# Per-block loads on the sync queue split into a layer-0 part and a high-rotation part, with the high rotations issued one block later

A Trainium2 kernel in raw Bass, reviewed for correctness before it was run.

## The reference

~~~python
import numpy as np
import jax
import jax.numpy as jnp
def _softmax(x, axis=-1):
    return jax.nn.softmax(x, axis=axis)
def _gelu(x):
    return jax.nn.gelu(x, approximate=True)
def _silu(x):
    return jax.nn.silu(x)
def _sigmoid(x):
    return jax.nn.sigmoid(x)
def _layernorm(x, axis=-1, eps=1e-05):
    m = jnp.mean(x, axis=axis, keepdims=True)
    v = jnp.var(x, axis=axis, keepdims=True)
    return (x - m) / jnp.sqrt(v + eps)
def _scatter_add(tgt, idx, src, axis=0):
    return tgt.at[idx].add(src)
def _segment_sum(src, seg, n):
    return jax.ops.segment_sum(src, seg, n)
kernel_name = 'mk_dlrm_tower_d1_rec_r8_5099cc'
def setup_inputs(seed: int=0):
    np.random.seed(seed)
    _w = jnp.asarray
    def _rec_inputs():
        import jax
        import jax.numpy as jnp
        _tk = jax.random.key(seed)
        dense_ctx = jax.random.normal(jax.random.fold_in(_tk, 190), (1024, 16), jnp.float32)
        ids = jnp.stack([jax.random.randint(jax.random.fold_in(_tk, 200 + f), (1024,), 0, v, jnp.int32) for f, v in enumerate([125000, 125000, 125000, 1250, 1000, 1000, 12500, 12500, 1000, 12500, 1000, 1250, 12500, 1250, 1000, 1250, 1000, 12500, 12500, 12500, 12500, 1250, 1000, 1000, 1250, 1000, 1250, 1000, 1250, 1250, 1000, 1000])], axis=1)
        tbl_0 = 0.05 * jax.random.normal(jax.random.fold_in(_tk, 500 + 0), (125000, 64), jnp.float32)
        tbl_1 = 0.05 * jax.random.normal(jax.random.fold_in(_tk, 500 + 1), (125000, 64), jnp.float32)
        tbl_2 = 0.05 * jax.random.normal(jax.random.fold_in(_tk, 500 + 2), (125000, 64), jnp.float32)
        tbl_3 = 0.05 * jax.random.normal(jax.random.fold_in(_tk, 500 + 3), (1250, 64), jnp.float32)
        tbl_4 = 0.05 * jax.random.normal(jax.random.fold_in(_tk, 500 + 4), (1000, 64), jnp.float32)
        tbl_5 = 0.05 * jax.random.normal(jax.random.fold_in(_tk, 500 + 5), (1000, 64), jnp.float32)
        tbl_6 = 0.05 * jax.random.normal(jax.random.fold_in(_tk, 500 + 6), (12500, 64), jnp.float32)
        tbl_7 = 0.05 * jax.random.normal(jax.random.fold_in(_tk, 500 + 7), (12500, 64), jnp.float32)
        tbl_8 = 0.05 * jax.random.normal(jax.random.fold_in(_tk, 500 + 8), (1000, 64), jnp.float32)
        tbl_9 = 0.05 * jax.random.normal(jax.random.fold_in(_tk, 500 + 9), (12500, 64), jnp.float32)
        tbl_10 = 0.05 * jax.random.normal(jax.random.fold_in(_tk, 500 + 10), (1000, 64), jnp.float32)
        tbl_11 = 0.05 * jax.random.normal(jax.random.fold_in(_tk, 500 + 11), (1250, 64), jnp.float32)
        tbl_12 = 0.05 * jax.random.normal(jax.random.fold_in(_tk, 500 + 12), (12500, 64), jnp.float32)
        tbl_13 = 0.05 * jax.random.normal(jax.random.fold_in(_tk, 500 + 13), (1250, 64), jnp.float32)
        tbl_14 = 0.05 * jax.random.normal(jax.random.fold_in(_tk, 500 + 14), (1000, 64), jnp.float32)
        tbl_15 = 0.05 * jax.random.normal(jax.random.fold_in(_tk, 500 + 15), (1250, 64), jnp.float32)
        tbl_16 = 0.05 * jax.random.normal(jax.random.fold_in(_tk, 500 + 16), (1000, 64), jnp.float32)
        tbl_17 = 0.05 * jax.random.normal(jax.random.fold_in(_tk, 500 + 17), (12500, 64), jnp.float32)
        tbl_18 = 0.05 * jax.random.normal(jax.random.fold_in(_tk, 500 + 18), (12500, 64), jnp.float32)
        tbl_19 = 0.05 * jax.random.normal(jax.random.fold_in(_tk, 500 + 19), (12500, 64), jnp.float32)
        tbl_20 = 0.05 * jax.random.normal(jax.random.fold_in(_tk, 500 + 20), (12500, 64), jnp.float32)
        tbl_21 = 0.05 * jax.random.normal(jax.random.fold_in(_tk, 500 + 21), (1250, 64), jnp.float32)
        tbl_22 = 0.05 * jax.random.normal(jax.random.fold_in(_tk, 500 + 22), (1000, 64), jnp.float32)
        tbl_23 = 0.05 * jax.random.normal(jax.random.fold_in(_tk, 500 + 23), (1000, 64), jnp.float32)
        tbl_24 = 0.05 * jax.random.normal(jax.random.fold_in(_tk, 500 + 24), (1250, 64), jnp.float32)
        tbl_25 = 0.05 * jax.random.normal(jax.random.fold_in(_tk, 500 + 25), (1000, 64), jnp.float32)
        tbl_26 = 0.05 * jax.random.normal(jax.random.fold_in(_tk, 500 + 26), (1250, 64), jnp.float32)
        tbl_27 = 0.05 * jax.random.normal(jax.random.fold_in(_tk, 500 + 27), (1000, 64), jnp.float32)
        tbl_28 = 0.05 * jax.random.normal(jax.random.fold_in(_tk, 500 + 28), (1250, 64), jnp.float32)
        tbl_29 = 0.05 * jax.random.normal(jax.random.fold_in(_tk, 500 + 29), (1250, 64), jnp.float32)
        tbl_30 = 0.05 * jax.random.normal(jax.random.fold_in(_tk, 500 + 30), (1000, 64), jnp.float32)
        tbl_31 = 0.05 * jax.random.normal(jax.random.fold_in(_tk, 500 + 31), (1000, 64), jnp.float32)
        _rk = jax.random.fold_in(_tk, 7)
        W_top1 = 0.0693375 * jax.random.normal(jax.random.fold_in(_tk, 801), (208, 512), jnp.float32)
        W_top2 = 0.0441942 * jax.random.normal(jax.random.fold_in(_tk, 802), (512, 256), jnp.float32)
        W_top3 = 0.0625 * jax.random.normal(jax.random.fold_in(_tk, 803), (256, 1), jnp.float32)
        b_top1 = jnp.zeros((512,), jnp.float32)
        b_top2 = jnp.zeros((256,), jnp.float32)
        return (dense_ctx, ids, tbl_0, tbl_1, tbl_2, tbl_3, tbl_4, tbl_5, tbl_6, tbl_7, tbl_8, tbl_9, tbl_10, tbl_11, tbl_12, tbl_13, tbl_14, tbl_15, tbl_16, tbl_17, tbl_18, tbl_19, tbl_20, tbl_21, tbl_22, tbl_23, tbl_24, tbl_25, tbl_26, tbl_27, tbl_28, tbl_29, tbl_30, tbl_31, W_top1, b_top1, W_top2, b_top2, W_top3)
    dense_ctx, ids, tbl_0, tbl_1, tbl_2, tbl_3, tbl_4, tbl_5, tbl_6, tbl_7, tbl_8, tbl_9, tbl_10, tbl_11, tbl_12, tbl_13, tbl_14, tbl_15, tbl_16, tbl_17, tbl_18, tbl_19, tbl_20, tbl_21, tbl_22, tbl_23, tbl_24, tbl_25, tbl_26, tbl_27, tbl_28, tbl_29, tbl_30, tbl_31, W_top1, b_top1, W_top2, b_top2, W_top3 = _rec_inputs()
    def _L0_rec_setup():
        import jax, jax.numpy as jnp
        import numpy as np
        B, F_SIZE, DIM = (256, 32, 64)
        LAYER_SIZES = (128, 128)
        def _cin_forward(inputs, Ws, bs):
            batch, _, dim = inputs.shape
            x0 = inputs
            h = inputs
            finals = []
            n_layers = len(Ws)
            for i in range(n_layers):
                H = h.shape[1]
                M = x0.shape[1]
                z = jnp.einsum('bhd,bmd->bhmd', h, x0).reshape(batch, H * M, dim)
                out = jnp.einsum('bcd,oc->bod', z, Ws[i]) + bs[i][None, :, None]
                out = jax.nn.relu(out)
                size = Ws[i].shape[0]
                if i != n_layers - 1:
                    h = out[:, :size // 2, :]
                    finals.append(out[:, size // 2:, :])
                else:
                    finals.append(out)
            result = jnp.concatenate(finals, axis=1)
            return jnp.sum(result, axis=-1)
        key = jax.random.key(seed)
        k1, k2, k3 = jax.random.split(key, 3)
        inputs = jax.random.normal(k1, (B, F_SIZE, DIM), dtype=jnp.float32)
        W0 = jax.random.normal(k2, (128, F_SIZE * F_SIZE), dtype=jnp.float32) * 0.03
        b0 = jnp.zeros((128,), dtype=jnp.float32)
        W1 = jax.random.normal(k3, (128, 64 * F_SIZE), dtype=jnp.float32) * 0.03
        b1 = jnp.zeros((128,), dtype=jnp.float32)
        return {'inputs': inputs, 'W0': W0, 'b0': b0, 'W1': W1, 'b1': b1}
    _L0_rec_all = _L0_rec_setup()
    _L0_rec_in = {k: v for k, v in _L0_rec_all.items() if k in ('W0', 'b0', 'W1', 'b1')}
    del _L0_rec_all
    return {'dense_ctx': dense_ctx, 'ids': ids, 'tbl_0': tbl_0, 'tbl_1': tbl_1, 'tbl_2': tbl_2, 'tbl_3': tbl_3, 'tbl_4': tbl_4, 'tbl_5': tbl_5, 'tbl_6': tbl_6, 'tbl_7': tbl_7, 'tbl_8': tbl_8, 'tbl_9': tbl_9, 'tbl_10': tbl_10, 'tbl_11': tbl_11, 'tbl_12': tbl_12, 'tbl_13': tbl_13, 'tbl_14': tbl_14, 'tbl_15': tbl_15, 'tbl_16': tbl_16, 'tbl_17': tbl_17, 'tbl_18': tbl_18, 'tbl_19': tbl_19, 'tbl_20': tbl_20, 'tbl_21': tbl_21, 'tbl_22': tbl_22, 'tbl_23': tbl_23, 'tbl_24': tbl_24, 'tbl_25': tbl_25, 'tbl_26': tbl_26, 'tbl_27': tbl_27, 'tbl_28': tbl_28, 'tbl_29': tbl_29, 'tbl_30': tbl_30, 'tbl_31': tbl_31, 'W_top1': W_top1, 'b_top1': b_top1, 'W_top2': W_top2, 'b_top2': b_top2, 'W_top3': W_top3, 'L0_rec_W0': _L0_rec_in['W0'], 'L0_rec_b0': _L0_rec_in['b0'], 'L0_rec_W1': _L0_rec_in['W1'], 'L0_rec_b1': _L0_rec_in['b1']}
def reference(dense_ctx, ids, tbl_0, tbl_1, tbl_2, tbl_3, tbl_4, tbl_5, tbl_6, tbl_7, tbl_8, tbl_9, tbl_10, tbl_11, tbl_12, tbl_13, tbl_14, tbl_15, tbl_16, tbl_17, tbl_18, tbl_19, tbl_20, tbl_21, tbl_22, tbl_23, tbl_24, tbl_25, tbl_26, tbl_27, tbl_28, tbl_29, tbl_30, tbl_31, W_top1, b_top1, W_top2, b_top2, W_top3, L0_rec_W0, L0_rec_b0, L0_rec_W1, L0_rec_b1):
    import jax
    import jax.numpy as jnp
    def _L0_rec_ref(inputs, W0, b0, W1, b1):
        import jax, jax.numpy as jnp
        import numpy as np
        B, F_SIZE, DIM = (256, 32, 64)
        LAYER_SIZES = (128, 128)
        def _cin_forward(inputs, Ws, bs):
            batch, _, dim = inputs.shape
            x0 = inputs
            h = inputs
            finals = []
            n_layers = len(Ws)
            for i in range(n_layers):
                H = h.shape[1]
                M = x0.shape[1]
                z = jnp.einsum('bhd,bmd->bhmd', h, x0).reshape(batch, H * M, dim)
                out = jnp.einsum('bcd,oc->bod', z, Ws[i]) + bs[i][None, :, None]
                out = jax.nn.relu(out)
                size = Ws[i].shape[0]
                if i != n_layers - 1:
                    h = out[:, :size // 2, :]
                    finals.append(out[:, size // 2:, :])
                else:
                    finals.append(out)
            result = jnp.concatenate(finals, axis=1)
            return jnp.sum(result, axis=-1)
        return _cin_forward(inputs, (W0, W1), (b0, b1))
    e = jnp.stack([tbl_0[ids[:, 0]], tbl_1[ids[:, 1]], tbl_2[ids[:, 2]], tbl_3[ids[:, 3]], tbl_4[ids[:, 4]], tbl_5[ids[:, 5]], tbl_6[ids[:, 6]], tbl_7[ids[:, 7]], tbl_8[ids[:, 8]], tbl_9[ids[:, 9]], tbl_10[ids[:, 10]], tbl_11[ids[:, 11]], tbl_12[ids[:, 12]], tbl_13[ids[:, 13]], tbl_14[ids[:, 14]], tbl_15[ids[:, 15]], tbl_16[ids[:, 16]], tbl_17[ids[:, 17]], tbl_18[ids[:, 18]], tbl_19[ids[:, 19]], tbl_20[ids[:, 20]], tbl_21[ids[:, 21]], tbl_22[ids[:, 22]], tbl_23[ids[:, 23]], tbl_24[ids[:, 24]], tbl_25[ids[:, 25]], tbl_26[ids[:, 26]], tbl_27[ids[:, 27]], tbl_28[ids[:, 28]], tbl_29[ids[:, 29]], tbl_30[ids[:, 30]], tbl_31[ids[:, 31]]], axis=1)
    z = _L0_rec_ref(e, L0_rec_W0, L0_rec_b0, L0_rec_W1, L0_rec_b1)
    z = z.reshape(z.shape[0], -1)
    h = jnp.concatenate([z, dense_ctx], axis=1)
    h = jnp.maximum(h @ W_top1 + b_top1, 0.0)
    h = jnp.maximum(h @ W_top2 + b_top2, 0.0)
    y = h @ W_top3
    return y
_drawn_inputs = setup_inputs
def setup_inputs(seed=0):
    import zlib
    import numpy as np
    out = dict(_drawn_inputs(seed))
    spreads = {'b_top1': (0.0, 2.0),
     'b_top2': (0.0, 2.0),
     'L0_rec_b0': (0.0, 0.1),
     'L0_rec_b1': (0.0, 0.568)}
    factors = {'tbl_0': 8.0,
     'tbl_1': 8.0,
     'tbl_2': 8.0,
     'tbl_3': 8.0,
     'tbl_4': 8.0,
     'tbl_5': 8.0,
     'tbl_6': 8.0,
     'tbl_7': 8.0,
     'tbl_8': 8.0,
     'tbl_9': 8.0,
     'tbl_10': 8.0,
     'tbl_11': 8.0,
     'tbl_12': 8.0,
     'tbl_13': 8.0,
     'tbl_14': 8.0,
     'tbl_15': 8.0,
     'tbl_16': 8.0,
     'tbl_17': 8.0,
     'tbl_18': 8.0,
     'tbl_19': 8.0,
     'tbl_20': 8.0,
     'tbl_21': 8.0,
     'tbl_22': 8.0,
     'tbl_23': 8.0,
     'tbl_24': 8.0,
     'tbl_25': 8.0,
     'tbl_26': 8.0,
     'tbl_27': 8.0,
     'tbl_28': 8.0,
     'tbl_29': 8.0,
     'tbl_30': 8.0,
     'tbl_31': 8.0,
     'L0_rec_W0': 8.0,
     'L0_rec_W1': 7.693,
     'dense_ctx': 8.0}
    for name, (base, spread) in spreads.items():
        noise = np.random.default_rng([zlib.crc32(name.encode()), seed]).standard_normal(out[name].shape)
        drawn = base * np.exp(spread * noise) if base else spread * noise
        out[name] = jnp.asarray(drawn.astype(out[name].dtype))
    for name, factor in factors.items():
        out[name] = (out[name] * factor).astype(out[name].dtype)
    return out
~~~

## The kernel before

This version passed the check below.

~~~python
import numpy as np
import concourse.bass as bass
from concourse import mybir
from contextlib import ExitStack
F32 = mybir.dt.float32
I32 = mybir.dt.int32
ALU = mybir.AluOpType
ACT = mybir.ActivationFunctionType
AX = mybir.AxisListType
P = 128
BATCH, FIELDS, DIM, DENSE = 1024, 32, 64, 16
OUT = 128
HID = OUT // 2
QUADS = P // FIELDS
ROWS = 16
COLS = ROWS * DIM
BLOCKS = BATCH // ROWS
BANK = 512
HALVES = COLS // BANK
ROTS = FIELDS // QUADS
L0_FULL = ROTS // 2
LOW = ROTS // 2
LEFT = FIELDS // 2
HBLKS = HID // FIELDS
PAIR = 2
assert PAIR == HBLKS == HALVES
L0_STEPS = LOW // PAIR
L1_STEPS = ROTS
STEPS = L0_STEPS + L1_STEPS
RING = 4
SPLIT = (1, 5)
NS = len(SPLIT)
L1_ORDER = [k + 1 if k in SPLIT else k - 1 if k - 1 in SPLIT else k for k in range(L1_STEPS)]
F32R = mybir.dt.float32r
TILES = BATCH // P
TILE_BLOCKS = P // ROWS
PITCH = BATCH * DIM + 1024
H1, H2 = 512, 256
C1, C2 = H1 // P, H2 // P
MN = BATCH // BANK
def l0_base(n):
    return L0_STEPS + (n - 1) * STEPS
def l1_base(n):
    return n * STEPS + 2 * L0_STEPS
def l1_used(n, k):
    return l1_base(n) + L1_ORDER.index(k) + 1
def is_first(n):
    return isinstance(n, int) and n == 0
LAST = BLOCKS - 1
LAST_BASE = l1_base(LAST) - L0_STEPS
L1_SLOT = [l1_base(b) % RING for b in range(2)]
assert 2 * STEPS % RING == 0
def cin_mlp(nc, ids, dense_t, w0_first, w0_second, w0l_first, w0l_second, w1, b0, b1, w_top1, b_top1, w_top2, b_top2, w_top3,
            tables, y):
    ctx = ExitStack()
    with ctx:
        def sb(name, shape, dt=F32):
            return ctx.enter_context(nc.sbuf_tensor(name, shape, dt))
        def pb(name, shape):
            return ctx.enter_context(nc.psum_tensor(name, shape, F32))
        def sem(name):
            return ctx.enter_context(nc.semaphore(name))
        fields_dram = nc.dram_tensor("fields_dram", (2 * FIELDS, PITCH), F32).ap()
        idx = [sb(f"idx{b}", [P, FIELDS], I32) for b in range(2)]
        emb = [sb(f"emb{b}", [P, FIELDS * DIM]) for b in range(2)]
        rot_low = [sb(f"rot_low{b}", [P, LOW, COLS]) for b in range(2)]
        rot_high = sb("rot_high", [P, ROTS - LOW, COLS])
        xrep = sb("xrep", [P, COLS])
        hrep = [sb(f"hrep{b}", [P, HBLKS, COLS]) for b in range(2)]
        prod = [sb(f"prod{r}", [P, PAIR, COLS]) for r in range(RING)]
        relu0 = sb("relu0", [P, COLS])
        relu1 = sb("relu1", [P, COLS])
        zh = [sb(f"zh{u}", [P, PAIR, COLS], F32R) for u in range(NS)]
        zl = [sb(f"zl{u}", [P, PAIR, COLS], F32R) for u in range(NS)]
        left_x = sb("left_x", [P, BANK])
        left_y = sb("left_y", [P, BANK])
        left_z = sb("left_z", [P, BANK])
        left_parts = sb("left_parts", [P, BANK], F32R)
        w0_sb = sb("w0_sb", [P, LOW, OUT])
        w0b_sb = sb("w0b_sb", [P, LOW, OUT])
        w0l_sb = sb("w0l_sb", [P, HALVES, OUT])
        w0lb_sb = sb("w0lb_sb", [P, HALVES, OUT])
        w0l_parts = sb("w0l_parts", [P, HALVES, OUT], F32R)
        w1h = sb("w1h", [P, NS * HBLKS, OUT], F32R)
        w1l = sb("w1l", [P, NS * HBLKS, OUT], F32R)
        w1_sb = sb("w1_sb", [P, L1_STEPS * HBLKS, OUT])
        b0_sb = sb("b0_sb", [P, 1])
        b1_sb = sb("b1_sb", [P, 1])
        wt1_sb = sb("wt1_sb", [P, 2, H1])
        bt1_sb = sb("bt1_sb", [P, C1])
        wt2_sb = sb("wt2_sb", [P, C1, H2])
        bt2_sb = sb("bt2_sb", [P, C2])
        wt3_sb = sb("wt3_sb", [P, C2])
        feat0 = sb("feat0", [P, BATCH])
        feat1 = sb("feat1", [P, BATCH])
        y_sb = sb("y_sb", [1, BATCH])
        h1_sb = [prod[c // PAIR][:, c % PAIR, :] for c in range(C1)]
        h2_sb = hrep[0]
        out0 = pb("out0", [P, COLS])
        out1 = pb("out1", [P, COLS])
        mlp_ps = pb("mlp_ps", [P, 2 * COLS])
        banks = [mlp_ps[:, j * BANK:(j + 1) * BANK] for j in range(4)] + \
                [out0[:, j * BANK:(j + 1) * BANK] for j in range(2)] + \
                [out1[:, j * BANK:(j + 1) * BANK] for j in range(2)]
        idx_loaded = [sem(f"idx_loaded{b}") for b in range(2)]
        gathered = [sem(f"gathered{b}") for b in range(2)]
        tile_started = sem("tile_started")
        scratch_written = sem("scratch_written")
        xrep_loaded = sem("xrep_loaded")
        left_loaded = sem("left_loaded")
        rot_low_loaded = [[sem(f"rot_low_loaded{b}_{k}") for k in range(LOW)] for b in range(2)]
        rot_high_loaded = [sem(f"rot_high_loaded{k}") for k in range(ROTS - LOW)]
        w0_loaded = sem("w0_loaded")
        w1_loaded = sem("w1_loaded")
        bias_loaded = sem("bias_loaded")
        top_loaded = sem("top_loaded")
        w0_folded = sem("w0_folded")
        w0l_rounded = sem("w0l_rounded")
        w0l_split = sem("w0l_split")
        w1_rounded = sem("w1_rounded")
        w1_split = sem("w1_split")
        zeroed = sem("zeroed")
        prod_made = sem("prod_made")
        prod_used = sem("prod_used")
        split_rounded = sem("split_rounded")
        split_made = sem("split_made")
        split_used = sem("split_used")
        left_made = sem("left_made")
        left_rounded = sem("left_rounded")
        left_split = sem("left_split")
        left_used = sem("left_used")
        relu0_made = sem("relu0_made")
        relu1_made = sem("relu1_made")
        hrep_made = sem("hrep_made")
        sum0_made = sem("sum0_made")
        sum1_made = sem("sum1_made")
        h1_done = sem("h1_done")
        h1_made = sem("h1_made")
        h2_done = sem("h2_done")
        h2_made = sem("h2_made")
        y_done = sem("y_done")
        y_made = sem("y_made")
        y_stored = sem("y_stored")
        block = ctx.enter_context(nc.Block())
        @block.gpsimd
        def _(pool):
            def gather(t, b, nth):
                pool.dma_start(idx[b][:, :], ids[bass.ds(t * P, P), :]).then_inc(idx_loaded[b], 16)
                pool.wait_ge(idx_loaded[b], nth * 16)
                pool.sem_inc(tile_started, 1)
                for f in range(FIELDS):
                    pool.indirect_dma_start(
                        out=emb[b][:, f * DIM:(f + 1) * DIM], out_offset=None, in_=tables[f],
                        in_offset=bass.IndirectOffsetOnAxis(ap=idx[b][:, f:f + 1], axis=0),
                    ).then_inc(gathered[b], 16)
            pool.memset(feat0[:, :], 0.0).then_inc(zeroed, 1)
            for t in range(2):
                gather(t, t, 1)
            with pool.Fori(1, TILES // 2) as pair:
                for b in range(2):
                    pool.wait_ge(scratch_written, (pair * 2 + (b - 1)) * 32)
                    gather(pair * 2 + b, b, pair + 1)
        @block.sync
        def _(sp):
            def write_scratch(t, b, nth):
                sp.wait_ge(gathered[b], nth * (16 * FIELDS))
                for c in range(2):
                    sp.dma_start(
                        fields_dram[c * FIELDS:(c + 1) * FIELDS, bass.ds(t * (P * DIM), P * DIM)].rearrange(
                            "f (p d) -> p f d", d=DIM),
                        emb[b][:, :].rearrange("p (f d) -> p f d", d=DIM)).then_inc(scratch_written, 16)
            def load_block(n, b, first=False):
                cols = bass.ds(n * COLS, COLS)
                fresh = first and b == 0
                if not fresh:
                    sp.wait_ge(left_made, n)
                for tile, row in ((left_x, 0), (left_y, LEFT)):
                    for q in range(QUADS):
                        sp.dma_start(tile[q * FIELDS:(q + 1) * FIELDS, :],
                                     fields_dram[row:row + LEFT, cols].rearrange("i (h c) -> h i c", h=HALVES)
                                     ).then_inc(left_loaded, 16)
                if not fresh:
                    sp.wait_ge(prod_made, L0_STEPS if first else l0_base(n - 1) + L0_STEPS)
                for q in range(QUADS):
                    sp.dma_start(xrep[q * FIELDS:(q + 1) * FIELDS, :],
                                 fields_dram[0:FIELDS, cols]).then_inc(xrep_loaded, 16)
                for k in range(ROTS):
                    if k < LOW and not first:
                        sp.wait_ge(prod_made, l1_base(n - 2) + k + 1)
                    if k >= LOW and not fresh:
                        sp.wait_ge(prod_made, l1_base(n - 1) + k + 1)
                    for q in range(QUADS):
                        r, part = k * QUADS + q, slice(q * FIELDS, (q + 1) * FIELDS)
                        tile = rot_low[b][part, k, :] if k < LOW else rot_high[part, k - LOW, :]
                        loaded = rot_low_loaded[b][k] if k < LOW else rot_high_loaded[k - LOW]
                        sp.dma_start(tile, fields_dram[r:r + FIELDS, cols]).then_inc(loaded, 16)
            def load_pair(pair):
                for b in range(2):
                    load_block(pair * 2 + b, b)
            write_scratch(0, 0, 1)
            sp.wait_ge(scratch_written, 32)
            for n in range(2):
                load_block(n, n, first=True)
            TP = TILE_BLOCKS // 2
            def tile(t, b, nth):
                with sp.Fori(1, TP - 1) as j:
                    load_pair(t * TP + j)
                write_scratch(t + 1, b, nth)
                load_pair(t * TP + (TP - 1))
                sp.wait_ge(scratch_written, (t + 2) * 32)
                load_pair(t * TP + TP)
            with sp.Fori(0, (TILES - 2) // 2) as u:
                tile(u * 2, 1, u + 1)
                tile(u * 2 + 1, 0, u + 2)
            tile(TILES - 2, 1, TILES // 2)
            with sp.Fori((TILES - 1) * TP + 1, TILES * TP) as j:
                load_pair(j)
            sp.wait_ge(y_made, MN)
            sp.dma_start(y.rearrange("b o -> o b"), y_sb[0:1, :]).then_inc(y_stored, 16)
            sp.wait_ge(y_stored, 16)
        @block.scalar
        def _(act):
            act.dma_start(w0_sb[:, :, :], w0_first).then_inc(w0_loaded, 16)
            act.dma_start(w0b_sb[:, :, :], w0_second).then_inc(w0_loaded, 16)
            act.dma_start(w0l_sb[:, :, :], w0l_first).then_inc(w0_loaded, 16)
            act.dma_start(w0lb_sb[:, :, :], w0l_second).then_inc(w0_loaded, 16)
            act.dma_start(b0_sb[:, :], b0).then_inc(bias_loaded, 16)
            act.dma_start(b1_sb[:, :], b1).then_inc(bias_loaded, 16)
            act.dma_start(w1_sb[:, :, :], w1).then_inc(w1_loaded, 16)
            act.wait_ge(zeroed, 1)
            act.dma_start(feat0[0:DENSE, :], dense_t).then_inc(top_loaded, 16)
            act.dma_start(wt1_sb[:, :, :], w_top1).then_inc(top_loaded, 16)
            act.dma_start(bt1_sb[:, :], b_top1).then_inc(top_loaded, 16)
            act.dma_start(wt2_sb[:, :, :], w_top2).then_inc(top_loaded, 16)
            act.dma_start(bt2_sb[:, :], b_top2).then_inc(top_loaded, 16)
            act.dma_start(wt3_sb[:, :], w_top3).then_inc(top_loaded, 16)
            def finish_l0(n, b):
                act.wait_ge(left_used, n + 1)
                if not is_first(n):
                    act.wait_ge(sum0_made, n)
                act.activation(relu0[HID:P, :], out0[HID:P, :], ACT.Relu,
                               bias=b0_sb[HID:P, :]).then_inc(relu0_made, 1)
                if not is_first(n) and not is_first(n - 1):
                    act.wait_ge(prod_made, l1_base(n - 2) + L1_STEPS)
                for j in range(HBLKS):
                    for q in range(QUADS):
                        h = slice(j * FIELDS, (j + 1) * FIELDS)
                        act.activation(hrep[b][q * FIELDS:(q + 1) * FIELDS, j, :], out0[h, :], ACT.Relu,
                                       bias=b0_sb[h, :]).then_inc(hrep_made, 1)
            def finish_l1(n, base=None):
                base = l1_base(n) if base is None else base
                act.wait_ge(prod_used, base + L1_STEPS)
                if not is_first(n):
                    act.wait_ge(sum1_made, n)
                act.activation(relu1[:, :], out1[:, :], ACT.Relu, bias=b1_sb[:, :]).then_inc(relu1_made, 1)
            def round_left(n):
                act.wait_ge(left_made, n + 1)
                if not is_first(n):
                    act.wait_ge(left_used, n)
                act.activation(left_parts[:, :], left_z[:, :], ACT.Copy).then_inc(left_rounded, 1)
            def round_split(n, u, b, slot, base=None):
                base = l1_base(n) if base is None else base
                act.wait_ge(prod_made, base + SPLIT[u] + 1)
                if not is_first(n):
                    act.wait_ge(prod_used, l1_used(n - 1, SPLIT[u]))
                act.activation(zh[u][:, :, :], prod[(slot + SPLIT[u]) % RING][:, :, :],
                               ACT.Copy).then_inc(split_rounded, 1)
            def period(n, b):
                round_left(n + 1)
                if not is_first(n):
                    finish_l1(n - 1)
                round_split(n, 0, b, L1_SLOT[b])
                finish_l0(n + 1, 1 - b)
                round_split(n, 1, b, L1_SLOT[b])
            act.wait_ge(w0_folded, 4)
            act.activation(w0l_parts[:, :, :], w0l_sb[:, :, :], ACT.Copy).then_inc(w0l_rounded, 1)
            act.wait_ge(w1_loaded, 16)
            for u in range(NS):
                act.activation(w1h[:, u * HBLKS:(u + 1) * HBLKS, :],
                               w1_sb[:, SPLIT[u] * HBLKS:(SPLIT[u] + 1) * HBLKS, :], ACT.Copy).then_inc(w1_rounded, 1)
            act.wait_ge(bias_loaded, 32)
            round_left(0)
            finish_l0(0, 0)
            for n in range(3):
                period(n, n % 2)
            with act.Fori(1, BLOCKS // 2 - 1) as i:
                period(i * 2 + 1, 1)
                period(i * 2 + 2, 0)
            finish_l1(LAST - 1)
            for u in range(NS):
                round_split(LAST, u, LAST % 2, LAST_BASE % RING, LAST_BASE)
            finish_l1(LAST, LAST_BASE)
            act.wait_ge(top_loaded, 96)
            for j in range(C1 * MN):
                c, half = j // MN, j % MN
                act.wait_ge(h1_done, j + 1)
                act.activation(h1_sb[c][:, half * BANK:(half + 1) * BANK], banks[j], ACT.Relu,
                               bias=bt1_sb[:, c:c + 1]).then_inc(h1_made, 1)
            for j in range(C2 * MN):
                c, half = j // MN, j % MN
                act.wait_ge(h2_done, j + 1)
                act.activation(h2_sb[:, c, half * BANK:(half + 1) * BANK], banks[j], ACT.Relu,
                               bias=bt2_sb[:, c:c + 1]).then_inc(h2_made, 1)
            for half in range(MN):
                act.wait_ge(y_done, half + 1)
                act.activation(y_sb[0:1, half * BANK:(half + 1) * BANK], banks[C2 * MN + half][0:1, :],
                               ACT.Copy).then_inc(y_made, 1)
        @block.vector
        def _(dve):
            dve.wait_ge(w0_loaded, 64)
            for rows, k in ((slice(FIELDS, HID), slice(0, 1)), (slice(HID, P), slice(0, 1)), (slice(0, P), slice(1, LOW))):
                nc.vector.tensor_tensor(w0_sb[rows, k, :], w0_sb[rows, k, :], w0b_sb[rows, k, :],
                                        ALU.add).then_inc(w0_folded, 1)
            nc.vector.tensor_tensor(w0l_sb[:, :, :], w0l_sb[:, :, :], w0lb_sb[:, :, :], ALU.add).then_inc(w0_folded, 1)
            dve.wait_ge(w0l_rounded, 1)
            for q in (1, 3):
                rows = slice(q * FIELDS, (q + 1) * FIELDS)
                nc.vector.tensor_tensor(w0l_parts[rows, :, :], w0l_sb[rows, :, :],
                                        w0l_parts[rows, :, :].bitcast(F32), ALU.subtract).then_inc(w0l_split, 1)
            for u in range(NS):
                dve.wait_ge(w1_rounded, u + 1)
                nc.vector.tensor_tensor(w1l[:, u * HBLKS:(u + 1) * HBLKS, :],
                                        w1_sb[:, SPLIT[u] * HBLKS:(SPLIT[u] + 1) * HBLKS, :],
                                        w1h[:, u * HBLKS:(u + 1) * HBLKS, :].bitcast(F32),
                                        ALU.subtract).then_inc(w1_split, 1)
            def twice(ap):
                return ap.unsqueeze(1).broadcast_to([P, PAIR, COLS])
            def product(slot, in0, in1):
                nc.vector.tensor_tensor(prod[slot % RING][:, :, :], in0, in1, ALU.mult).then_inc(prod_made, 1)
            def wait_l1_freed(n, k):
                if k in SPLIT:
                    dve.wait_ge(split_made, n * NS + SPLIT.index(k) + 1)
                else:
                    dve.wait_ge(prod_used, l1_used(n, k))
            def products_l0(n, b, slot, nth, before=None):
                dve.wait_ge(left_loaded, (n + 1) * (2 * 16 * QUADS))
                if not is_first(n):
                    dve.wait_ge(left_split, n)
                nc.vector.tensor_tensor(left_z[:, :], left_x[:, :], left_y[:, :], ALU.mult).then_inc(left_made, 1)
                dve.wait_ge(xrep_loaded, (n + 1) * (16 * QUADS))
                for t in range(L0_STEPS):
                    for k in range(t * PAIR, (t + 1) * PAIR):
                        dve.wait_ge(rot_low_loaded[b][k], nth * (16 * QUADS))
                    if before is not None:
                        wait_l1_freed(before, L1_STEPS - RING + t)
                    product(slot + t, twice(xrep[:, :]), rot_low[b][:, t * PAIR:(t + 1) * PAIR, :])
                    if t == 0:
                        dve.wait_ge(left_rounded, n + 1)
                        nc.vector.tensor_tensor(left_parts[HID:P, :], left_z[HID:P, :],
                                                left_parts[HID:P, :].bitcast(F32), ALU.subtract).then_inc(left_split, 1)
            def split(n, u, slot):
                dve.wait_ge(split_rounded, n * NS + u + 1)
                nc.vector.tensor_tensor(zl[u][:, :, :], prod[(slot + SPLIT[u]) % RING][:, :, :],
                                        zh[u][:, :, :].bitcast(F32), ALU.subtract).then_inc(split_made, 1)
            def products_l1(n, b, slot, base, l0_steps=L0_STEPS):
                dve.wait_ge(hrep_made, (n + 1) * (HBLKS * QUADS))
                for k in range(L1_STEPS):
                    if k >= LOW:
                        dve.wait_ge(rot_high_loaded[k - LOW], (n + 1) * (16 * QUADS))
                    if k >= RING:
                        if k - RING in SPLIT:
                            dve.wait_ge(split_made, n * NS + SPLIT.index(k - RING) + 1)
                        else:
                            dve.wait_ge(prod_used, base + L1_ORDER.index(k - RING) + 1)
                    elif k >= RING - l0_steps:
                        dve.wait_ge(prod_used, base - l0_steps + k - (RING - l0_steps) + 1)
                    elif is_first(n):
                        dve.wait_ge(prod_used, base - RING + k + 1)
                    else:
                        wait_l1_freed(n - 1, L1_STEPS - RING + l0_steps + k)
                    product(slot + k, hrep[b][:, :, :],
                            twice(rot_low[b][:, k, :] if k < LOW else rot_high[:, k - LOW, :]))
                    if k - 1 in SPLIT:
                        split(n, SPLIT.index(k - 1), slot)
                    if k == 2 and not is_first(n):
                        sum_l1(n - 1)
            def sum_l0(n):
                dve.wait_ge(relu0_made, n + 1)
                nc.vector.tensor_reduce(feat0[HID:P, bass.ds(n * ROWS, ROWS)],
                                        relu0[HID:P, :].rearrange("p (r d) -> p r d", d=DIM),
                                        AX.X, ALU.add).then_inc(sum0_made, 1)
            def sum_l1(n):
                dve.wait_ge(relu1_made, n + 1)
                nc.vector.tensor_reduce(feat1[:, bass.ds(n * ROWS, ROWS)],
                                        relu1[:, :].rearrange("p (r d) -> p r d", d=DIM),
                                        AX.X, ALU.add).then_inc(sum1_made, 1)
            def period(n, b, nth_next):
                products_l0(n + 1, 1 - b, L1_SLOT[b] - L0_STEPS, nth_next, None if is_first(n) else n - 1)
                sum_l0(n)
                products_l1(n, b, L1_SLOT[b], l1_base(n))
            dve.wait_ge(zeroed, 1)
            products_l0(0, 0, 0, 1)
            period(0, 0, 1)
            with dve.Fori(0, BLOCKS // 2 - 1) as i:
                period(i * 2 + 1, 1, i + 2)
                period(i * 2 + 2, 0, i + 2)
            sum_l0(LAST)
            products_l1(LAST, LAST % 2, LAST_BASE, LAST_BASE, 0)
            sum_l1(LAST)
        @block.tensor
        def _(pe):
            def step(slot, s, w, out, start, stop):
                pe.wait_ge(prod_made, s + 1)
                for j in range(PAIR):
                    for half in range(HALVES):
                        c = slice(half * BANK, (half + 1) * BANK)
                        mm = nc.tensor.matmul(out[:, c], w[:, j, :], prod[slot % RING][:, j, c],
                                              start=start and j == 0, stop=stop and j == PAIR - 1)
                mm.then_inc(prod_used, 1)
            def matmuls_l0(n, s, slot):
                if not is_first(n):
                    pe.wait_ge(relu0_made, n)
                    pe.wait_ge(hrep_made, n * (HBLKS * QUADS))
                for t in range(L0_STEPS):
                    step(slot + t, s + t, w0_sb[:, t * PAIR:(t + 1) * PAIR, :], out0, t == 0, False)
                pe.wait_ge(left_split, n + 1)
                for half in range(HALVES):
                    mm = nc.tensor.matmul(out0[:, half * BANK:(half + 1) * BANK], w0l_parts[:, half, :],
                                          left_parts[:, :], start=False, stop=True)
                mm.then_inc(left_used, 1)
            def matmuls_l1(n, s, slot):
                if not is_first(n):
                    pe.wait_ge(relu1_made, n)
                for at, k in enumerate(L1_ORDER):
                    start, stop = at == 0, at == L1_STEPS - 1
                    if k not in SPLIT:
                        step(slot + k, s + k, w1_sb[:, k * HBLKS:(k + 1) * HBLKS, :], out1, start, stop)
                        continue
                    u = SPLIT.index(k)
                    pe.wait_ge(split_made, n * NS + u + 1)
                    for j in range(HBLKS):
                        for w, z in ((w1h, zh[u]), (w1l, zh[u]), (w1h, zl[u])):
                            for half in range(HALVES):
                                c = slice(half * BANK, (half + 1) * BANK)
                                mm = nc.tensor.matmul(out1[:, c], w[:, u * HBLKS + j, :], z[:, j, c],
                                                      start=False, stop=False)
                    mm.then_inc(prod_used, 1)
            def period(n, b):
                matmuls_l0(n + 1, l0_base(n + 1), L1_SLOT[b] - L0_STEPS)
                matmuls_l1(n, l1_base(n), L1_SLOT[b])
            pe.wait_ge(w0_folded, 4)
            pe.wait_ge(w0l_split, 2)
            matmuls_l0(0, 0, 0)
            pe.wait_ge(w1_split, NS)
            period(0, 0)
            with pe.Fori(0, BLOCKS // 2 - 1) as i:
                period(i * 2 + 1, 1)
                period(i * 2 + 2, 0)
            matmuls_l1(LAST, LAST_BASE, LAST_BASE)
            pe.wait_ge(top_loaded, 96)
            pe.wait_ge(sum0_made, BLOCKS)
            pe.wait_ge(sum1_made, BLOCKS)
            for c in range(C1):
                for half in range(MN):
                    cols = slice(half * BANK, (half + 1) * BANK)
                    for k, feat in enumerate((feat0, feat1)):
                        mm = nc.tensor.matmul(banks[c * MN + half], wt1_sb[:, k, c * P:(c + 1) * P], feat[:, cols],
                                              start=k == 0, stop=k == 1)
                    mm.then_inc(h1_done, 1)
            pe.wait_ge(h1_made, C1 * MN)
            for c in range(C2):
                for half in range(MN):
                    cols = slice(half * BANK, (half + 1) * BANK)
                    for k in range(C1):
                        mm = nc.tensor.matmul(banks[c * MN + half], wt2_sb[:, k, c * P:(c + 1) * P],
                                              h1_sb[k][:, cols], start=k == 0, stop=k == C1 - 1)
                    mm.then_inc(h2_done, 1)
            pe.wait_ge(h2_made, C2 * MN)
            for half in range(MN):
                cols = slice(half * BANK, (half + 1) * BANK)
                for k in range(C2):
                    mm = nc.tensor.matmul(banks[C2 * MN + half][0:1, :], wt3_sb[:, k:k + 1], h2_sb[:, k, cols],
                                          start=k == 0, stop=k == C2 - 1)
                mm.then_inc(y_done, 1)
def lay_out(inputs):
    a = {name: np.asarray(v) for name, v in inputs.items()}
    i = np.arange(FIELDS)
    w0 = a["L0_rec_W0"].reshape(OUT, FIELDS, FIELDS)
    w1 = a["L0_rec_W1"].reshape(OUT, HID, FIELDS)
    first = np.stack([w0[:, i, (i + r) % FIELDS].T for r in range(LEFT + 1)])
    second = np.stack([w0[:, (i + r) % FIELDS, i].T for r in range(LEFT + 1)])
    w1r = np.stack([np.stack([w1[:, j * FIELDS + i, (i + r) % FIELDS].T for j in range(HBLKS)])
                    for r in range(FIELDS)])
    full = lambda w: w[:LEFT].reshape(LOW, P, OUT).transpose(1, 0, 2)
    def left(w):
        t = np.zeros((QUADS, HALVES, LEFT, HALVES, OUT), w.dtype)
        for half in range(HALVES):
            t[:, half, :, half, :] = w[LEFT, :LEFT]
        return t.reshape(P, HALVES, OUT)
    top1 = a["W_top1"]
    pad = np.zeros((HID - DENSE, H1), top1.dtype)
    tile0 = np.concatenate([top1[HID + OUT:], pad, top1[:HID]])
    return {
        "ids": a["ids"], "dense_t": a["dense_ctx"].T,
        "w0_first": full(first), "w0_second": full(second),
        "w0l_first": left(first), "w0l_second": left(second),
        "w1": w1r.reshape(ROTS, QUADS, HBLKS, FIELDS, OUT).transpose(1, 3, 0, 2, 4).reshape(P, L1_STEPS * HBLKS, OUT),
        "b0": a["L0_rec_b0"].reshape(P, 1), "b1": a["L0_rec_b1"].reshape(P, 1),
        "w_top1": np.stack([tile0, top1[HID:HID + OUT]], axis=1),
        "b_top1": a["b_top1"].reshape(C1, P).T,
        "w_top2": a["W_top2"].reshape(C1, P, H2).transpose(1, 0, 2),
        "b_top2": a["b_top2"].reshape(C2, P).T,
        "w_top3": a["W_top3"].reshape(C2, P).T,
        **{f"tbl_{f}": a[f"tbl_{f}"] for f in range(FIELDS)},
    }
def kernel(**inputs):
    import concourse.bacc as bacc
    from concourse.bass_utils import run_bass_kernel_spmd
    nc = bacc.Bacc("TRN2", target_bir_lowering=False, num_devices=1)
    arrays, aps = {}, {}
    for name, a in lay_out(inputs).items():
        a = np.ascontiguousarray(a)
        arrays[f"in_{name}"] = a
        aps[name] = nc.dram_tensor(f"in_{name}", a.shape, mybir.dt.from_np(a.dtype), kind="ExternalInput").ap()
    y = nc.dram_tensor("out_y", (BATCH, 1), F32, kind="ExternalOutput").ap()
    tables = [aps.pop(f"tbl_{f}") for f in range(FIELDS)]
    cin_mlp(nc, tables=tables, y=y, **aps)
    r = run_bass_kernel_spmd(nc, [arrays], core_ids=[0])
    return r.results[0]["out_y"]
~~~

## The change

The change splits the loading of a block into `load_l0` (left operands, `xrep`, low rotations) and `load_high` (the rotations held in the single `rot_high` buffer). In the sync queue, the layer-0 loads of block n now come before the high rotations of block n-1. The next block's layer-0 operands therefore no longer queue behind high-rotation loads that wait for the end of the previous layer-1 pass. The first two blocks are peeled, and a final `load_high(LAST)` drains the lag.

~~~diff
--- before.py
+++ after.py
@@ -168,40 +168,45 @@
                     sp.dma_start(
                         fields_dram[c * FIELDS:(c + 1) * FIELDS, bass.ds(t * (P * DIM), P * DIM)].rearrange(
                             "f (p d) -> p f d", d=DIM),
                         emb[b][:, :].rearrange("p (f d) -> p f d", d=DIM)).then_inc(scratch_written, 16)
-            def load_block(n, b, first=False):
+            def load_rotations(n, k, tile, loaded):
+                for q in range(QUADS):
+                    r = k * QUADS + q
+                    sp.dma_start(tile[q * FIELDS:(q + 1) * FIELDS, :],
+                                 fields_dram[r:r + FIELDS, bass.ds(n * COLS, COLS)]).then_inc(loaded, 16)
+            def load_l0(n, b):
                 cols = bass.ds(n * COLS, COLS)
-                fresh = first and b == 0
-                if not fresh:
+                if not is_first(n):
                     sp.wait_ge(left_made, n)
                 for tile, row in ((left_x, 0), (left_y, LEFT)):
                     for q in range(QUADS):
                         sp.dma_start(tile[q * FIELDS:(q + 1) * FIELDS, :],
                                      fields_dram[row:row + LEFT, cols].rearrange("i (h c) -> h i c", h=HALVES)
                                      ).then_inc(left_loaded, 16)
-                if not fresh:
-                    sp.wait_ge(prod_made, L0_STEPS if first else l0_base(n - 1) + L0_STEPS)
+                if not is_first(n):
+                    sp.wait_ge(prod_made, L0_STEPS if isinstance(n, int) else l0_base(n - 1) + L0_STEPS)
                 for q in range(QUADS):
-                    sp.dma_start(xrep[q * FIELDS:(q + 1) * FIELDS, :],
-                                 fields_dram[0:FIELDS, cols]).then_inc(xrep_loaded, 16)
-                for k in range(ROTS):
-                    if k < LOW and not first:
+                    sp.dma_start(xrep[q * FIELDS:(q + 1) * FIELDS, :], fields_dram[0:FIELDS, cols]
+                                 ).then_inc(xrep_loaded, 16)
+                for k in range(LOW):
+                    if not isinstance(n, int):
                         sp.wait_ge(prod_made, l1_base(n - 2) + k + 1)
-                    if k >= LOW and not fresh:
+                    load_rotations(n, k, rot_low[b][:, k, :], rot_low_loaded[b][k])
+            def load_high(n):
+                for k in range(LOW, ROTS):
+                    if not is_first(n):
                         sp.wait_ge(prod_made, l1_base(n - 1) + k + 1)
-                    for q in range(QUADS):
-                        r, part = k * QUADS + q, slice(q * FIELDS, (q + 1) * FIELDS)
-                        tile = rot_low[b][part, k, :] if k < LOW else rot_high[part, k - LOW, :]
-                        loaded = rot_low_loaded[b][k] if k < LOW else rot_high_loaded[k - LOW]
-                        sp.dma_start(tile, fields_dram[r:r + FIELDS, cols]).then_inc(loaded, 16)
+                    load_rotations(n, k, rot_high[:, k - LOW, :], rot_high_loaded[k - LOW])
             def load_pair(pair):
                 for b in range(2):
-                    load_block(pair * 2 + b, b)
+                    load_l0(pair * 2 + b, b)
+                    load_high(pair * 2 + (b - 1))
             write_scratch(0, 0, 1)
             sp.wait_ge(scratch_written, 32)
             for n in range(2):
-                load_block(n, n, first=True)
+                load_l0(n, n)
+            load_high(0)
             TP = TILE_BLOCKS // 2
             def tile(t, b, nth):
                 with sp.Fori(1, TP - 1) as j:
                     load_pair(t * TP + j)
@@ -214,8 +219,9 @@
                 tile(u * 2 + 1, 0, u + 2)
             tile(TILES - 2, 1, TILES // 2)
             with sp.Fori((TILES - 1) * TP + 1, TILES * TP) as j:
                 load_pair(j)
+            load_high(LAST)
             sp.wait_ge(y_made, MN)
             sp.dma_start(y.rearrange("b o -> o b"), y_sb[0:1, :]).then_inc(y_stored, 16)
             sp.wait_ge(y_stored, 16)
         @block.scalar
~~~

## The check

The check is the build for the chip, then a run in the instruction-level simulator with its race detector on. The run must end, and the outputs must be finite and agree with the reference within bounds. The ways it can end:

A. it passes
B. a data race: two accesses to the same memory (SBUF, PSUM or DRAM) that nothing orders, a PSUM bank conflict among them
C. a semaphore race: a wait that different increments can meet, or an increment or clear that is not ordered with a wait and can change what the wait sees
D. deadlock or hang: instructions wait on each other for ever, whether the build finds the cycle, the simulator stops, or the run times out
E. NaN or inf turns up in an output or on the way
F. wrong values: finite, but they differ from the reference by more than the check allows
G. a read of memory that was never written or still holds another tile's data, or an access out of bounds
H. the build refuses the kernel: no space, an operand or instruction that the hardware rules do not allow, or a check of the builder such as low-precision accumulation
I. the chip stops the program with an error

## The review, before the run

Constants: LOW=4, ROTS=8, L0_STEPS=2, L1_STEPS=8, STEPS=10, so `l0_base(n)=10n-8` and `l1_base(n)=10n+4`. The DVE produces L0(0), L0(1), L1(0), L0(2), L1(1), and so on. Products 1-2 are L0(0), 3-4 are L0(1), 5-12 are L1(0) and 13-14 are L0(2).

**New queue order.** SP now issues L0(0), L0(1), H(0), L0(2), H(1), ..., L0(63), H(62), H(63).
- A symbolic L0(n) waits for L0(n-1) products and for k<4 of L1(n-2). Neither needs a later load.
- H(n) waits for `l1_base(n - 1) + k + 1`, k=4..7. Those products need H(n-1), which is already issued. There is no cycle.
- H(63) waits for 629..632, the last four products of L1(62). `LAST_BASE` is 632, so the count agrees.

**`rot_high`.** It has one buffer, freed by the exact product that read slice k. `rot_high_loaded` gains 64 per block and the DVE waits for `(n + 1) * (16 * QUADS)`. Safe.

**Scratch.** Every tile has its own columns in `fields_dram`. The lagging H(n-1) reads an already written tile. Safe.

**Indices.** `pair * 2 + (b - 1)` is at least 1 because pair starts at 1. The Pool loop already uses this form. Shapes and row ranges are unchanged.

**Peeled blocks 0 and 1.** Block 1 waits for `left_made` 1 and `prod_made` 2, which is the end of L0(0). It fills the fresh `rot_low[1]`. Correct.

**Least trust: the `isinstance(n, int)` tests in `load_l0`.** They replace the explicit `first` flag and assume that a Python int means block 0 or 1. But `tile(TILES - 2, 1, TILES // 2)` passes t=6 as a plain int. Inside it, `load_pair(t * TP + (TP - 1))` is `load_pair(27)` and `load_pair(t * TP + TP)` is `load_pair(28)`. Blocks 54, 55, 56 and 57 therefore arrive as ints. The old code used the full waits for them because `first` was False.

For block 54:
- Just before it, `load_high(52)` waits up to `prod_made` 522, the end of L1(51).
- `left_made >= 54` is still waited for. The DVE raises it at `left_z` of block 53, before product 523.
- The `xrep` wait becomes `prod_made >= L0_STEPS`, that is 2, long since met. It should be `l0_base(53)+2` = 524. Products 523 and 524 of block 53 read `xrep` through `twice(xrep[:, :])`, and nothing orders them before the DMA writes of block 54.
- The `rot_low[0]` waits are skipped by `if not isinstance(n, int)`. They should be 525..528. L1(52) reads `rot_low[0]` in those four products while block 54 is written over it.

The write_scratch(7) DMAs in between do not hold SP until those products finish. They wait only for `gathered[1]`, and SP does not wait for `scratch_written` until after `load_pair(27)`. The window is also real in time: each product is a 2048-element fp32 `tensor_tensor`, which the Trainium skill's VectorE page measures at about 2.3 µs. SP needs only to issue the eight left DMAs before the `xrep` ones. Blocks 55-57 repeat the fault.

A secondary effect is on `xrep_loaded`. Block 54's increments can start before the DVE's wait for 54*64 is ordered, so that count could mix two blocks' DMAs. The data writes land before their increments, so the memory race should be reported first. Without a detector, the overwritten operands would give wrong values for the affected blocks.

**Unchanged parts.** PE, ACT, PSUM use, float32r splits and the MLP tail are untouched. Nothing reads unwritten memory, because every count still totals correctly.

A 2%, B 84%, C 7%, D 1%, E 0.5%, F 4%, G 0.5%, H 0.5%, I 0.5%.

Forecast: B.

## The result

The version failed with a data race.

~~~text
RaceCondition: Single-core race (core 0)
WRITE(xrep) without proper synchronization with prior op READ(xrep) which is DVE instruction #847, but this WRITE is only synchronized with DVE instructions through #844. The current op is SDMA packets on HWDGE queue of SP (qSPDynamicHW) engines 0,1,2,3,4,5,6,7,8,9,10,11,12,13,14,15 (#2384 on engine 0).
Prior Instruction I-4667 : DVE TensorTensor wait:S[split_made]>=R[DVE_tmp_4637] out=[dt.float32@prod3_set:[[2048, 128], [1, 2048]]] in=[dt.float32@xrep_set:[[1024, 128], [0, 2], [1, 1024]], dt.float32@rot_low1_set+2048:[[4096, 128], [1, 2048]]] op=AluOpType.mult  update:S[prod_made]++1
Current Instruction I-3599 :  SP DMACopy wait:S[prod_made]>=2 out=[dt.float32@xrep_set:[[1024, 32], [1, 1024]]] in=[dt.float32@fields_dram_set+55296:[[66560, 32], [1, 1024]]] queue=qSPDynamicHW mode=Copy oob_is_err=True cce_op=AluOpType.bypass single_packet=False ant_dge_precooked=True  update:S[xrep_loaded]+=16
~~~

## The repair

A later version passed the same check. Against the failing version:

~~~diff
--- before.py
+++ after.py
@@ -44,8 +44,10 @@
     return n * STEPS + 2 * L0_STEPS
 def l1_used(n, k):
     return l1_base(n) + L1_ORDER.index(k) + 1
+def is_past(n, m):
+    return not isinstance(n, int) or n > m
 def is_first(n):
-    return isinstance(n, int) and n == 0
+    return not is_past(n, 0)
 LAST = BLOCKS - 1
 LAST_BASE = l1_base(LAST) - L0_STEPS
 L1_SLOT = [l1_base(b) % RING for b in range(2)]
@@ -184,12 +186,12 @@
                                      fields_dram[row:row + LEFT, cols].rearrange("i (h c) -> h i c", h=HALVES)
                                      ).then_inc(left_loaded, 16)
                 if not is_first(n):
-                    sp.wait_ge(prod_made, L0_STEPS if isinstance(n, int) else l0_base(n - 1) + L0_STEPS)
+                    sp.wait_ge(prod_made, l0_base(n - 1) + L0_STEPS if is_past(n, 1) else L0_STEPS)
                 for q in range(QUADS):
                     sp.dma_start(xrep[q * FIELDS:(q + 1) * FIELDS, :], fields_dram[0:FIELDS, cols]
                                  ).then_inc(xrep_loaded, 16)
                 for k in range(LOW):
-                    if not isinstance(n, int):
+                    if is_past(n, 1):
                         sp.wait_ge(prod_made, l1_base(n - 2) + k + 1)
                     load_rotations(n, k, rot_low[b][:, k, :], rot_low_loaded[b][k])
             def load_high(n):
~~~

## Which parts matter

Each of these was run through the same check:

- only the part of the repair at lines 47 to 48 (from `def is_first(n):`) of the failing version: failed with a data race, as before
- the repair without its part at lines 187 to 187 (from `sp.wait_ge(prod_made, L0_STEPS if isinstance(n, int) else l0_base(n - `) of the failing version: failed with a data race, as before
- the repair without its part at lines 192 to 192 (from `if not isinstance(n, int):`) of the failing version: failed with a data race ("RaceCondition: Single-core race (core 0) / WRITE(rot_low0) without proper synchronization with prior op READ(rot_low0) which is DVE instruction #849, but this WRITE is only synchronized with DVE instructions through #847. The current op is SDMA packets on HWDGE queue of SP (qSPDynamicHW) engines 0,1,2,3,4,5,6,7,8,9,10,11,12,13,14,15 (#2388 on engine 0). / Prior Instruction I-4684 : DVE TensorTensor wait:S[prod_used]>=R[DVE_tmp_4681] out=[dt.float32@prod0_set:[[2048, 128], [1, 2048]]] in=[dt.float32@hrep0_set:[[2048, 128], [1, 2048]], dt.float32@rot_low0_")

## Why

**The fault.** The change dropped the `first` flag and let the Python type of `n` choose the waits in `load_l0`:
- `sp.wait_ge(prod_made, L0_STEPS if isinstance(n, int) else l0_base(n - 1) + L0_STEPS)`
- `if not isinstance(n, int):` before the `rot_low` waits

An int was taken to mean block 0 or 1. But `tile(TILES - 2, 1, TILES // 2)` passes `t` = 6 as an int. Its calls `load_pair(t * TP + (TP - 1))` and `load_pair(t * TP + TP)` therefore become `load_pair(27)` and `load_pair(28)`. Blocks 54 to 57 arrive as ints and get the start-up waits. The earlier version left `first` False for them and used the full waits.

**The message.** The write reads `fields_dram` at offset 55296 = 54 × 1024, so it loads block 54. Its wait is `S[prod_made]>=2`, which is `L0_STEPS`; the wait it needs is `l0_base(53)` + 2 = 524.

DVE instructions can be counted from the code. There are 8 in the preamble, 4 for `products_l0(0, 0, 0, 1)`, 15 for `period(0, 0, 1)` and 16 for each later period. After period 51 the count is 27 + 51 × 16 = 843. Period 52 then runs:
- #844: `left_z` of block 53
- #845: first product of block 53
- #846: the left split
- #847: second product of block 53

The operands agree. #847 writes `prod3`, reads `rot_low1` at +2048, and waits on `split_made`, because `wait_l1_freed` is called with k = 5, which is in `SPLIT`.

SP's last effective wait is `sp.wait_ge(left_made, n)` with n = 54, which #844 meets. Hence "only synchronized with DVE instructions through #844". Products #845 and #847 read `xrep` through `twice(xrep[:, :])`, and nothing orders them before the DMA.

**The repair.** `is_past(n, 1)` asks whether the block is beyond the peeled ones, for a loop value and an int alike. Two lines carry it:
- The `xrep` line restores `prod_made` >= 524 for block 54. The repair without it fails with a data race.
- The `rot_low` line restores 525 to 528. The repair without it races on `rot_low0`: it is ordered through #847 by the restored 524, while #849 is the reader. By the count, #848 is `sum_l0` of block 52 and #849 is the first layer-1 product of block 52.

So there were two faults, and the `xrep` one came first in queue order.

`is_past` is defined because those two lines, and the rewritten `is_first`, call it. Rewriting `is_first` changes nothing: for every n here, `not is_past(n, 0)` gives the same answer as the old test. That part alone still races.

This is a cure and does not merely silence the check: SP again holds each `xrep` and `rot_low` DMA of blocks 54 to 57 until the product that last reads its target has completed. The reordering itself, with `load_high` one block behind, is unchanged in the version that passes.

**Not settled.** The run stopped at block 54. By the code, blocks 55 to 57 have the same missing waits, but no message shows them. No run shows which values would have come out, nor whether early increments of `xrep_loaded` would also have confused the DVE's count.

## On a chip

It can do harm on a chip: SP may overwrite `xrep` and `rot_low` while the products of blocks 53 and 52 still read them, giving finite wrong rows of `y` with nothing in the kernel to catch it. This rests on the code and on the Trainium skill's page "VectorE: DVE Perf Modes", where a 2048-element fp32 `tensor_tensor` takes about 2.3 µs, so the window is real. Whether the DMA would actually land inside it was not run.

## The review in hindsight

The review named the fault, the letter and both buffers at risk, `xrep` (the one reported) among them. The deciding step was to follow the calls that reach `load_l0` and ask what type `n` has there: "But `tile(TILES - 2, 1, TILES // 2)` passes t=6 as a plain int." From that it derived blocks 54 to 57, the stale wait of 2 and the needed 524.

It then looked for anything else that might order the pair. It found that `left_made` is raised by `left_z`, before product 523, and that `write_scratch` does not hold SP until those products finish. The message's "through #844" is that same `left_made` edge. It also listed the missing 525..528 waits on `rot_low[0]` as a separate gap; the run without that part of the repair raced on `rot_low0` with the first of those four products.

## What to carry to other kernels

When a change replaces an explicit flag by a test on whether a loop index is a Python int, list every call site, including peeled trips at the end of the loop, and evaluate the test there. A constant index need not be a small one: write the condition on its value. For each wait that a branch weakens or skips, compute the semaphore count needed by the last reader of that buffer, and check each buffer separately, since here restoring one wait only exposed the race on the next buffer.
